# A change to a kernel

A Trainium2 kernel in raw Bass. Each change is traced through the code before it is run; then its result is given, and at the end why.

## The inputs

The reference program's inputs, by name, type and shape:

~~~text
L0_attn_u: float32 [4, 1024, 256]
L0_attn_Wq: float32 [256, 256]
L0_attn_bq: float32 [256]
L0_attn_Wk: float32 [256, 256]
L0_attn_bk: float32 [256]
L0_attn_Wv: float32 [256, 256]
L0_attn_bv: float32 [256]
L0_attn_ssm_k_kernel: float32 [256, 512]
L0_attn_ssm_k_D: float32 [256]
L0_attn_ssm_kernel: float32 [32, 512]
L0_attn_D: float32 [32]
L0_attn_Wo: float32 [256, 256]
L0_attn_bo: float32 [256]
L0_ffn_Wr: float32 [256, 8]
L0_ffn_W1: float32 [8, 256, 1024]
L0_ffn_W2: float32 [8, 1024, 256]
L0_c: float32 [4, 256]
L0_wmod: float32 [256, 1536]
~~~

## The kernel

This version passes the check below. Parts that the changes do not touch are left out, as marked.

~~~python
from contextlib import ExitStack, contextmanager
import numpy as np
import concourse.bass as bass
from concourse import mybir
ALU = mybir.AluOpType
ACT = mybir.ActivationFunctionType
AX = mybir.AxisListType
F32 = mybir.dt.float32
I32 = mybir.dt.int32
U32 = mybir.dt.uint32
F32R = mybir.dt.float32r
P = 128
B, L, D = 4, 1024, 256
TB = L // P
TILES = B * TB
DC = D // P
# ... lines 17 to 28 left out
OFFS = TAPS // P + 1
TOEP = OFFS * P
PAD = P + TAPS + P
E, F, TOPK = 8, 1024, 2
TOKENS = B * L
CAP = -(-TOKENS * TOPK * 5 // (4 * E))
# ... lines 35 to 45 stand in the diff
OUT_ROWS = TOKENS + CAP
LISTS = E * BLOCKS
REST = LISTS - BLOCKS
HALF_ROWS = TOKENS // 2
MAGIC = 12582912.0
FIRST, PAIR, LAST = range(GROUPS), range(GROUPS, 3 * GROUPS), range(GROUPS, 2 * GROUPS)
# ... lines 52 to 58 left out
RADIX, ROUNDS = 8, 10
# ... lines 60 to 66 left out
BANK = 512
ARENA = 27648
def constants():
# ... lines 70 to 76 left out
    token = (np.arange(B)[None, None, :] * L + np.arange(TB)[None, :, None] * P + p[:, None, None]).reshape(P, TILES)
    code = np.where(token < HALF_ROWS, token - HALF_ROWS, token - HALF_ROWS + 1)
    trash = TOKENS + (np.arange(LISTS)[None, :] % BLOCKS) * P + p[:, None] - HALF_ROWS
    table = np.concatenate([np.tile(np.arange(1, P + 1), (P, 1)), np.tile(np.arange(LISTS), (P, 1)), code, trash], axis=1)
    return {
        "dft": forward,
        "idft": np.ascontiguousarray(forward.T),
        "ident": np.eye(P, dtype=np.float32),
# ... lines 85 to 92 left out
class Chain:
    def __init__(self, eng, sem):
        self.eng, self.sem, self.base, self.n = eng, sem, 0, 0
    def link(self, instruction):
        self.n += 1
        instruction.then_inc(self.sem, 1)
        self.eng.wait_ge(self.sem, self.base + self.n)
# ... lines 100 to 107 left out
def adaln_block(nc, u, w_qkv, b_all, k_taps, kD, ssm, sD, w_out, Wr, W1, W2, cT, wmod, K, out):
    with ExitStack() as ctx:
        def sb(name, shape, dt=F32):
            return ctx.enter_context(nc.sbuf_tensor(name, shape, dt))
        def sem(name):
            return ctx.enter_context(nc.semaphore(name))
        qkv = sb("qkv", [P, TILES, WIDE])
        qkv_at = nc.sbuf_base - 4 * TILES * WIDE
        arena = sb("arena", [P, ARENA])
        arena_at = nc.sbuf_base - 4 * ARENA
        qkv_r = nc.alloc_sbuf_tensor_at("qkv_rounded", [P, TILES, WIDE], F32R, offset=qkv_at)
        arena_r = nc.alloc_sbuf_tensor_at("arena_rounded", [P, ARENA], F32R, offset=arena_at)
        ps = ctx.enter_context(nc.psum_tensor("ps", [P, 8, BANK], F32))
        def parts(name, start, shape):
            size = int(np.prod(shape[1:]))
            return parts_at(name, (start, start + size), shape)
        def parts_at(name, starts, shape):
            return [nc.alloc_sbuf_tensor_at(f"{name}_{part}", shape, F32R, offset=arena_at + 4 * start)
                    for start, part in zip(starts, ("high", "low"))]
# ... lines 127 to 157 left out
        kv_buf = [region(R1 + 2048 * i, 2048).rearrange("p (t j i) -> p t j i", t=TILES, i=NJ) for i in range(2)]
# ... lines 159 to 169 left out
        routing = region(MA0, 2048).rearrange("p (a t e) -> p a t e", a=8, t=TILES)
        logits, _, top_v, top_f, first, second, routed, slot_t = (routing[:, a] for a in range(8))
        both = routing[:, 4:6]
# ... lines 173 to 181 left out
        picked = region(T0 + 2048, 256).rearrange("p (t e) -> p t e", t=TILES)
        top_i = region(T0 + 2304, 256).bitcast(U32).rearrange("p (t e) -> p t e", t=TILES)
        gate_cols = region(T0 + 2816, 256).rearrange("p (r e b q) -> p r e b q", r=2, e=E, b=B)
        row_max, row_sum = (region(T0 + 2560 + TILES * i, TILES) for i in range(2))
        chosen = region(T0 + 2048, 512).rearrange("p (r t e) -> p r t e", r=2, t=TILES)
        slot = region(T0 + 2656, 64).rearrange("p (r t) -> p r t", r=2)
        slot_hi = region(T0 + 1280, 64).rearrange("p (r t) -> p r t", r=2)
        code_rest, after_half, unused = (region(T0 + start, LISTS) for start in (1408, 1536, 1616))
        table = region(T0 + 3584, P + 2 * LISTS + TILES)
# ... lines 191 to 198 stand in the diff
        code_of = [arena_r[:, start:start + TILES * REST].rearrange("p (t n) -> p t n", n=REST)
                   for start in (KK0 + TILES * BLOCKS, IT)]
        w_raw = [qkv[:, 16 * i:16 * i + 16, 0:D] for i in range(2)]
        w1_parts = [parts(f"w1_{i}", start, [P, DC * F]) for i, start in enumerate((R1, IT))]
        w2_parts = [arena_r[:, FT:FT + 4096].rearrange("p (a f d) -> p a f d", a=2, d=D),
                    qkv_r[:, 0:16, 2 * D:3 * D].rearrange("p (a f) d -> p a f d", a=2)]
        hid_parts = parts("hidden", KK0, [P, FC * BANK])
        xeT_parts = [[arena_r[:, R2 + 1024 * (2 * a + dc) + 256:R2 + 1024 * (2 * a + dc) + 768] for dc in range(DC)]
                     for a in range(2)]
        y_sb = [region(R2 + 1024 * i, D) for i in range(RING)]
        gate_rows, x_rows, prob_rows = (qkv[:, 16:16 + BLOCKS, lo:hi] for lo, hi in ((D, 2 * D), (2 * D, 3 * D), (3 * D, WIDE)))
        turned_marks = [region(R2 + 768 + 1024 * i, P) for i in range(2)]
        ident = sb("ident_sb", [P, P])
# ... lines 212 to 234 left out
        count = sb("count", [P, RADIX], F32R)
# ... lines 236 to 240 left out
        chain_v, chain_g = sem("vector_chain"), sem("gpsimd_chain")
        idle_set, x_half_in, var_half, std_half, shift_half, h_half, wmod_late_in = (
            sem(n) for n in ("idle_set", "x_half_in", "var_half", "std_half", "shift_half", "h_half", "wmod_late_in"))
        consts_in, c_in, w_qkv_in, kk_in, kD_in, ssm_in, wmod_in, bias_in, dft_in, idft_in = (
            sem(n) for n in ("consts_in", "c_in", "w_qkv_in", "kk_in", "kD_in", "ssm_in", "wmod_in",
                             "bias_in", "dft_in", "idft_in"))
        eps_set, exp_c, siluT_ready, modT_psum, modT_ready, mod_psum, mod_read, mod_ready, mod_out = (
            sem(n) for n in ("eps_set", "exp_c", "siluT_ready", "modT_psum", "modT_ready", "mod_psum", "mod_read",
                             "mod_ready", "mod_out"))
        ident_in, wo_in = sem("ident_in"), sem("wo_in")
        kkT_ready, kk_spec_psum, ssm_ready, ssm_out = (
            sem(n) for n in ("kkT_ready",
                             "kk_spec_psum", "ssm_ready", "ssm_out"))
        kk_copied, taps_ready = sem("kk_copied"), sem("taps_ready")
        x_in = [sem(f"x_in{i}") for i in range(2)]
        w_qkv_high, w_qkv_low, h_full_ready, hT_low = (
            sem(n) for n in ("w_qkv_high", "w_qkv_low", "h_full_ready", "hT_low"))
        var_ready, std_ready, x_shift_ready, h_ready, hT_psum, hT_high, qkv_psum, qkv_ready = (
            sem(n) for n in ("var_ready", "std_ready", "x_shift_ready", "h_ready", "hT_psum", "hT_high", "qkv_psum",
                             "qkv_ready"))
        spec_psum, spec_ready, parity_used, conv_psum, conv_ready = (
            sem(n) for n in ("spec_psum", "spec_ready", "parity_used", "conv_psum", "conv_ready"))
        k_turned = [sem(f"k_turned{i}") for i in range(2)]
        fold_ready = [sem(f"fold_ready{parity}") for parity in range(2)]
        toep_in = [sem(f"toep_in{i}") for i in range(2)]
        toep_high, toep_low, kv_ready, kv_high, kv_low, mix_psum, mix_read, mod_d_in = (
            sem(n) for n in ("toep_high", "toep_low", "kv_ready", "kv_high", "kv_low", "mix_psum", "mix_read", "mod_d_in"))
        x_again_in = [sem(f"x_again_in{i}") for i in range(2)]
        wo_ready, head_summed, yT_psum, yT_ready, attn_psum, x2_ready, var2_ready, std2_ready = (
            sem(n) for n in ("wo_ready", "head_summed", "yT_psum", "yT_ready", "attn_psum", "x2_ready",
                             "var2_ready", "std2_ready"))
        bo_ready, x_ready = sem("bo_ready"), sem("x_ready")
        shift_ready, norm2_ready, h2_psum, h2_ready, h2T_psum, h2T_ready, logit_psum, logit_ready = (
            sem(n) for n in ("shift_ready", "norm2_ready", "h2_psum", "h2_ready", "h2T_psum", "h2T_ready",
                             "logit_psum", "logit_ready"))
        ones_ready = sem("ones_ready")
        cand_ready, signs_ready = sem("cand_ready"), sem("signs_ready")
        h2_by_pool = sem("h2_by_pool")
        centred, exp_done, gate_ready, gateT_psum, count_ready, count_psum, slots_ready, slotT_psum = (
            sem(n) for n in ("centred", "exp_done", "gate_ready", "gateT_psum", "count_ready",
                             "count_psum", "slots_ready", "slotT_psum"))
        w_high, w_low, xeT_high, xeT_low, hid_high, hid_low = (
            sem(n) for n in ("w_high", "w_low", "xeT_high", "xeT_low", "hid_high", "hid_low"))
        waited, table_in, gates_out, rows_out, x2_out = (
            sem(n) for n in ("waited", "table_in", "gates_out", "rows_out", "x2_out"))
        mark_psum, mark_copied = sem("mark_psum"), sem("mark_copied")
        lanes_ready, codes_ready, code_psum, rest_copied, from_ready, to_ready = (
            sem(n) for n in ("lanes_ready", "codes_ready", "code_psum", "rest_copied", "from_ready", "to_ready"))
# ... lines 289 to 294 stand in the diff
        modT_ps = ps[:, 0, 0:4 * DC * B].rearrange("p (m c b) -> p m c b", m=4, c=DC)
        tile_view = qkv[:, :, :].rearrange("p (t b) n -> p t b n", b=B)
        def rows_of(b, lo, hi):
            return tile_view[:, :, bass.ds(b, 1), lo:hi].rearrange("p t o n -> p t (o n)")
        def mod_of(table, b, m, shape):
            return table[:, bass.ds(b, 1), m, :].to_broadcast(shape)
# ... lines 301 to 304 left out
        def backwards(v):
            last = v[:, v.shape[1] - 1:v.shape[1]]
            return bass.AP(last.tensor, last.offset, [last.ap[0], [-1, v.shape[1]]])
# ... lines 308 to 311 left out
        real, imag = slice(0, JR), slice(JR, JT)
# ... lines 313 to 316 left out
        def columns(unit):
            return slice(unit % 2 * COLS, unit % 2 * COLS + COLS)
        def join_parities(dst, src):
            even, odd = (parity_tiles(src, o) for o in range(2))
            nc.vector.tensor_tensor(dst[:, 0:JR // 2], even, odd, ALU.add)
            return nc.vector.tensor_tensor(dst[:, JR // 2:JR], even, odd, ALU.subtract)
# ... lines 323 to 331 left out
        def taps_of(unit):
            return (part[:, :, columns(unit)].unsqueeze(2).to_broadcast([P, JR, 2, COLS]) for part in (kk_real, kk_imag))
# ... lines 334 to 337 left out
        def real_difference(link):
            link(nc.vector.tensor_tensor(t0, t0, t1, ALU.subtract))
# ... lines 340 to 345 left out
        def folded_product(dve, link, unit):
            if unit >= 3:
                dve.wait_ge(conv_psum, CT * (unit - 2))
            for parity, op in enumerate((ALU.add, ALU.subtract)):
                for part, v in enumerate((t0, s_im)):
                    j = part * JP // 2
# ... lines 352 to 354 left out
        def w_piece(q, part, piece):
            if piece >= PIECES // 2:
                f = 2 * (piece - PIECES // 2)
                return w2_parts[q][:, part, f:f + 2]
            return w1_parts[q][part][:, PIECE * piece:PIECE * piece + PIECE].rearrange("p (s f) -> p s f", f=D)
        def raw_piece(q, piece):
            return w_raw[q][:, 2 * piece:2 * piece + 2]
        def at(pair, k):
            e, g = pair * 2 + k // GROUPS, k % GROUPS
            return e, g, pair * 2 * GROUPS + k, pair * 2 * BLOCKS + k // GROUPS * BLOCKS + FIRST_BLOCK[g], k // GROUPS * BLOCKS + FIRST_BLOCK[g]
        block = ctx.enter_context(nc.Block())
        @block.sync
        def _(sp):
# ... lines 368 to 372 left out
            sp.dma_start(ident[:], K["ident"]).then_inc(ident_in, 16)
# ... lines 374 to 382 left out
            for dst, name in ((sign, "sign"), (group_ones, "group_ones"),
# ... lines 384 to 386 left out
                sp.dma_start(dst[:], K[name]).then_inc(consts_in, 16)
# ... lines 388 to 460 left out
        def _(pool):
# ... lines 462 to 470 left out
            nc.gpsimd.tensor_tensor(wqkv_parts[0][1][:], wqkvT[:, 0], wqkv_parts[0][0][:].bitcast(F32),
                                    ALU.subtract).then_inc(w_qkv_low, 1)
            for b in range(B):
                for g in range(4):
                    high, low = (hT_parts[b % 2][a][:, g % 2, g // 2 * BANK:(g // 2 + 1) * BANK] for a in range(2))
                    pool.wait_ge(hT_high, 4 * b + g + 1)
                    nc.gpsimd.tensor_tensor(low, h_full[g % 2], high.bitcast(F32), ALU.subtract).then_inc(hT_low, 1)
# ... lines 478 to 481 left out
            with pool.Fori(0, HEADS // 2) as hh:
                for s in range(2):
                    h = hh * 2 + s
                    pool.wait_ge(toep_high, h + 1)
                    nc.gpsimd.tensor_tensor(toep_parts[s][1][:], backwards(toep_raw[s]), toep_parts[s][0][:].bitcast(F32),
                                            ALU.subtract).then_inc(toep_low, 1)
                    for g in range(4):
                        pool.wait_ge(kv_high, 4 * h + g + 1)
                        quarter = slice(512 * g, 512 * g + 512)
                        nc.gpsimd.tensor_tensor(kv_parts[s][1][:, quarter], kv_flat[s][:, quarter],
                                                kv_parts[s][0][:, quarter].bitcast(F32), ALU.subtract).then_inc(kv_low, 1)
            def weights_low(e, pieces):
                q = e % 2
                for piece in pieces:
                    pool.wait_ge(w_high, PIECES * e + piece + 1)
                    nc.gpsimd.tensor_tensor(w_piece(q, 1, piece), raw_piece(q, piece), w_piece(q, 0, piece).bitcast(F32),
                                            ALU.subtract).then_inc(w_low, 1)
# ... lines 499 to 544 left out
            for i in range(RING):
                pool.wait_ge(added[i], 16 * len(range(i, LISTS, RING)))
        @block.scalar
        def _(act):
            def copy(dst, src):
                return nc.scalar.activation(dst, src, ACT.Copy)
# ... lines 551 to 566 left out
            def h_high(b, pieces=range(4)):
                for g in pieces:
                    half, dc = g // 2, g % 2
                    act.wait_ge(h_full_ready, 4 * b + g + 1)
                    copy(hT_parts[b % 2][0][:, dc, half * BANK:(half + 1) * BANK], h_full[g % 2]).then_inc(hT_high, 1)
# ... lines 572 to 576 left out
            for dc in range(DC):
                copy(wqkv_parts[dc][0][:], wqkvT[:, dc]).then_inc(w_qkv_high, 1)
# ... lines 579 to 614 left out
            with act.Fori(0, HEADS // 2) as hh:
                for s in range(2):
# ... lines 617 to 619 left out
                    copy(toep_parts[s][0][:], backwards(toep_raw[s])).then_inc(toep_high, 1)
                    for g in range(4):
                        act.wait_ge(kv_ready, 4 * h + g + 1)
                        quarter = slice(512 * g, 512 * g + 512)
                        copy(kv_parts[s][0][:, quarter], kv_flat[s][:, quarter]).then_inc(kv_high, 1)
            def y_turned(b):
                for g in range(4):
                    act.wait_ge(yT_psum, 4 * b + g + 1)
                    copy(yT[:, g // 2, (g % 2) * BANK:(g % 2 + 1) * BANK], ps[:, g % 2]).then_inc(yT_ready, 1)
# ... lines 629 to 637 left out
            def h2_turned(b):
                for g in range(4):
                    half, dc = g // 2, g % 2
                    act.wait_ge(h2T_psum, 4 * b + g + 1)
                    nc.scalar.activation(h2T[b][:, dc, half * BANK:(half + 1) * BANK], ps[:, 2 + g % 2], ACT.Identity,
                                         scale=modT[:, 3, dc, b:b + 1], bias=modT[:, 1, dc, b:b + 1]).then_inc(h2T_ready, 1)
# ... lines 644 to 647 left out
            def h2_rows(n):
                b, m = ROWS_BY_POOL + n // 4, n % 4
                act.wait_ge(h2_psum, n + 1)
                copy(tile_view[:, 2 * m:2 * m + 2, b, 2 * D:3 * D],
                     ps[:, 6 + m % 2].rearrange("p (t d) -> p t d", t=2)).then_inc(h2_ready, 1)
            act.wait_ge(consts_in, 16 * 7)
            copy(group_ones_r, group_ones[:]).then_inc(ones_ready, 1)
# ... lines 655 to 665 left out
            def weights_high(e, q, pieces):
                for piece in pieces:
                    copy(w_piece(q, 0, piece), raw_piece(q, piece)).then_inc(w_high, 1)
# ... lines 669 to 679 left out
                        last = nc.scalar.activation(ps[:, (2, 4, 5)[i], 0:256], ps[:, 0, 0:256], ACT.Sign, scale=-1.0,
                                                    bias=cand[:, d:d + 1].bitcast(F32), accum_out=signs[:, d:d + 1])
                last.then_inc(signs_ready, 1)
                if n < PIECES:
                    h2_rows(n)
                    weights_high(0, 0, (n,))
# ... lines 686 to 692 stand in the diff
                    copy(xeT_parts[0][dc], ps[:, 6 + dc]).then_inc(xeT_high, 1)
            def groups(pair, ks):
                for k in ks:
                    e, g, n, kb, local = at(pair, k)
                    width = NB[g] * P
                    for f in range(FC):
                        act.wait_ge(hid_psum, FC * n + f + 1)
                        nc.scalar.activation(hid_parts[0][:, BANK * f:BANK * f + width], ps[:, f % 4, 0:width],
                                             ACT.Relu).then_inc(hid_high, 1)
                    if ks is not LAST or g < GROUPS - 1:
                        turned(n + 1)
                    if ks is not LAST:
                        kk = k // GROUPS + 1
                        pieces = (PIECES_OF_FIRST if ks is FIRST else PIECES_OF)[g]
# ... lines 707 to 709 left out
                    for t in range(NB[g]):
                        i = (local + t) % RING
                        act.wait_ge(ye_psum, kb + t + 1)
                        if ks is not FIRST or local + t >= RING:
                            act.wait_ge(added[i], (pair * (2 * BLOCKS // RING) + (local + t) // RING) * 16)
                        nc.scalar.activation(y_sb[i], ps[:, 4 + (local + t) % 2, D:2 * D], ACT.Copy,
                                             scale=prob_rows[:, FIRST_BLOCK[g] + t, bass.ds(e, 1)]).then_inc(ye_part, 1)
# ... lines 717 to 723 stand in the diff
            groups(PAIRS, LAST)
        @block.vector
        def _(dve):
            chain = Chain(dve, chain_v)
            link = chain.link
            def tt(o, a, b_, op):
                return nc.vector.tensor_tensor(o, a, b_, op)
# ... lines 731 to 764 left out
            def h_rows(b, pieces=range(4)):
                for g in pieces:
                    dc = g % 2
# ... lines 768 to 770 left out
                    nc.vector.tensor_scalar(h_full[g % 2], ps[:, g], modT[:, 2, dc, b:b + 1], modT[:, 0, dc, b:b + 1],
                                            ALU.mult, ALU.add).then_inc(h_full_ready, 1)
            def clamp(m):
# ... lines 774 to 776 left out
                link(tt(clamp_b[0:B, :], clamp_b[0:B, :], v, ALU.max))
                nc.vector.tensor_scalar_max(clamp_b[0:B, :], clamp_b[0:B, :], 0.25)
                link(nc.vector.tensor_scalar_add(clamp_a[0:B, :], clamp_a[0:B, :], -1.0))
                link(tt(v, clamp_a[0:B, :], clamp_b[0:B, :], ALU.mult))
# ... lines 781 to 789 left out
            def taps_joined():
# ... lines 791 to 793 left out
                for dst, part in ((kk_real, real), (kk_imag, imag)):
                    last = join_parities(dst.unsqueeze(2), kk_parity_view[:, part])
                link(last)
                dve.sem_inc(taps_ready, 1)
            def qkv_rows(b, t):
                dve.wait_ge(qkv_psum, TB * b + t + 1)
                bank = 4 + 2 * (t % 2)
# ... lines 801 to 842 left out
            tt(siluT[:], c_sb[:], c_exp[:], ALU.mult).then_inc(siluT_ready, 1)
# ... lines 844 to 854 left out
            tt(wqkv_parts[1][1][:], wqkvT[:, 1], wqkv_parts[1][0][:].bitcast(F32), ALU.subtract).then_inc(w_qkv_low, 1)
# ... lines 856 to 904 left out
            def products(h, s):
                for g in range(4):
                    tiles = slice(8 * g, 8 * g + 8)
                    k_i = qkv[:, tiles, bass.ds(h * NJ + 2 * D, NJ)].unsqueeze(2).to_broadcast([P, 8, NJ, NJ])
                    v_j = qkv[:, tiles, bass.ds(h * NJ + D, NJ)].unsqueeze(3).to_broadcast([P, 8, NJ, NJ])
                    tt(kv_buf[s][:, tiles], k_i, v_j, ALU.mult).then_inc(kv_ready, 1)
            def gate_and_sum(h, s):
                for g in range(4):
                    tiles = slice(8 * g, 8 * g + 8)
# ... lines 914 to 936 left out
            tt(bo_gated, bias[:, 3 * D:4 * D].unsqueeze(1).to_broadcast([P, B, D]), mod_d[:, :, 0, :], ALU.mult).then_inc(bo_ready, 1)
            gate_and_sum(HEADS - 2, 0)
            for b in range(B):
                tt(wo_gated[:, b], woT, mod_d[:, b, 0:1, :].to_broadcast([P, DC, D]), ALU.mult).then_inc(wo_ready, 1)
            gate_and_sum(HEADS - 1, 1)
            def add_bias(b):
                dve.wait_ge(bo_ready, 1)
                dve.wait_ge(x_again_in[b % 2], 16 * (b // 2 + 1))
                tt(x_again[b % 2], x_again[b % 2], bo_gated[:, b:b + 1, :].to_broadcast(ALL), ALU.add).then_inc(x_ready, 1)
            def residual(b):
# ... lines 947 to 949 left out
                tt(rows_of(b, D, 2 * D), att, x_again[b % 2], ALU.add).then_inc(x2_ready, 1)
# ... lines 951 to 967 left out
            def centre_logits(b):
# ... lines 969 to 973 left out
                tt(row, row, greatest.unsqueeze(2).to_broadcast(ROUTES), ALU.subtract).then_inc(centred, 1)
            def choose_experts(b):
# ... lines 976 to 992 left out
                for which, mask in ((lower, first), (total, second)):
                    last = tt(of_row(mask, b), ids, which.unsqueeze(2).to_broadcast(ROUTES), ALU.is_equal)
                link(last)
                gate, mark = of_row(picked, b), of_row(routed, b)
                link(tt(mark, of_row(first, b), of_row(second, b), ALU.add))
                link(tt(gate, prob, mark, ALU.mult))
                link(nc.vector.tensor_scalar_add(mark, mark, -1.0))
                for r in range(2):
                    last = tt(gate_cols[:, r, :, b].rearrange("p e q -> p q e"), gate[:, r::2], mark[:, r::2], ALU.add)
# ... lines 1002 to 1018 left out
            nc.vector.tensor_scalar(count[:], expert_id[:], 0.0, float(GATES // 2), ALU.mult, ALU.add)
# ... lines 1020 to 1025 left out
            for n in range(ROUNDS):
                for d in range(1, EXACT + 1):
                    last = nc.vector.tensor_scalar(junk[d - 1], gate_l, cand[:, d:d + 1].bitcast(F32), None, ALU.is_ge, ALU.add,
                                                   accum_out=count[:, d:d + 1])
                last.then_inc(count_ready, 1)
                link(tt(next_cand.bitcast(I32), cand[:].unsqueeze(1).to_broadcast(SQUARE),
# ... lines 1032 to 1037 left out
            link(tt(cand[:, 1:2], cand[:, 0:1], digit_int[:, RADIX * (ROUNDS - 1) + 1:RADIX * (ROUNDS - 1) + 2], ALU.add))
            nc.vector.tensor_scalar(junk[0], gate_l, cand[:, 1:2].bitcast(F32), None, ALU.is_ge, ALU.add,
                                    accum_out=count[:, 1:2]).then_inc(count_ready, 1)
# ... lines 1041 to 1043 left out
            link(tt(theta[:].bitcast(F32), reached[:, 0, 0:1], cand[:, 0:1].bitcast(F32), ALU.max))
            th = theta[:].bitcast(F32)
            nc.vector.tensor_scalar(is_gt, gate_l, th, None, ALU.is_gt, ALU.add, accum_out=count[:, 0:1])
            nc.vector.tensor_scalar(is_eq, gate_l, th, None, ALU.is_equal, ALU.add,
                                    accum_out=count[:, 1:2]).then_inc(count_ready, 1)
# ... lines 1049 to 1054 left out
            link(tt(scan, scan, keep, ALU.add))
# ... lines 1056 to 1058 left out
            for par in range(2):
                dst = slot_t.rearrange("p (q r b) e -> p q r b e", r=2, b=B)[:, :, par]
                src = ps[:, 2, par * P:(par + 1) * P].rearrange("p (e b q) -> p q b e", e=E, b=B)
                last = nc.vector.tensor_copy(dst, src)
            link(last)
            link(tt(chosen, slot_t.unsqueeze(1).to_broadcast([P, 2, TILES, E]), both, ALU.mult))
            link(nc.vector.tensor_reduce(slot, chosen, AX.X, ALU.add))
            link(nc.vector.tensor_scalar(slot_hi, slot, 1.0 / P, -(P + 1) / 2 / P, ALU.mult, ALU.add))
            link(nc.vector.tensor_scalar_add(slot_hi, slot_hi, MAGIC))
            nc.vector.tensor_scalar_add(slot_hi_ps, slot_hi, -MAGIC)
            link(nc.vector.tensor_scalar_add(slot_hi, slot_hi, -MAGIC))
# ... lines 1070 to 1081 stand in the diff
                    lanes = lane.unsqueeze(1).unsqueeze(1).to_broadcast(shape)
                    slots = slot_lo_ps[:, 1, 8 * c:8 * c + 8].rearrange("p (t o) -> p t o", o=2).unsqueeze(3).to_broadcast(shape)
                else:
                    dst, shape = lane_first[:, 8 * c:8 * c + 8], [P, 8, P]
                    lanes = lane.unsqueeze(1).to_broadcast(shape)
                    slots = slot_lo_ps[:, 0, 8 * c:8 * c + 8].unsqueeze(2).to_broadcast(shape)
                tt(dst, lanes, slots, ALU.is_equal).then_inc(lanes_ready, 1)
            def row_numbers(v, lo, hi):
                late, none = after_half[:, lo:hi], unused[:, lo:hi]
                nc.vector.tensor_scalar(late, v, 0.0, -1.0, ALU.is_gt, ALU.mult)
                link(nc.vector.scalar_tensor_tensor(none, v, 0.0, trash[:, lo:hi], ALU.is_equal, ALU.mult))
                nc.vector.scalar_tensor_tensor(from_row[:, lo:hi], v, float(HALF_ROWS), late, ALU.add, ALU.add).then_inc(from_ready, 1)
                link(tt(none, none, late, ALU.add))
                nc.vector.scalar_tensor_tensor(to_row[:, lo:hi], v, float(HALF_ROWS), none, ALU.add, ALU.add).then_inc(to_ready, 1)
            mark_blocks(code_0, slot_hi_ps[:, 0], 0, BLOCKS)
# ... lines 1097 to 1108 stand in the diff
                for dc in range(DC):
                    dve.wait_ge(xeT_high, DC * n + dc + 1)
                    tt(xeT_parts[1][dc], ps[:, 6 + dc], xeT_parts[0][dc].bitcast(F32), ALU.subtract).then_inc(xeT_low, 1)
            def rest_of_rows():
                dve.wait_ge(code_psum, 3)
                dve.wait_ge(rest_copied, 1)
                link(tt(code_rest[:, 0:REST], code_rest[:, 0:REST], ps[:, 3, 2 * P:2 * P + REST], ALU.add))
                row_numbers(code_rest[:, 0:REST], BLOCKS, LISTS)
            def groups(pair, ks):
                for k in ks:
                    e, g, n, kb, local = at(pair, k)
                    width = NB[g] * P
                    for f in range(FC):
                        dve.wait_ge(hid_high, FC * n + f + 1)
                        nc.vector.scalar_tensor_tensor(hid_parts[1][:, BANK * f:BANK * f + width], ps[:, f % 4, 0:width], 0.0,
                                                       hid_parts[0][:, BANK * f:BANK * f + width].bitcast(F32),
                                                       ALU.max, ALU.subtract).then_inc(hid_low, 1)
                    if ks is not LAST or g < GROUPS - 1:
                        turned(n + 1)
                    for t in range(NB[g]):
                        i, block = (local + t) % RING, FIRST_BLOCK[g] + t
                        dve.wait_ge(ye_part, kb + t + 1)
                        nc.vector.scalar_tensor_tensor(y_sb[i], ps[:, 4 + (local + t) % 2, 0:D], prob_rows[:, block, bass.ds(e, 1)],
                                                       y_sb[i], ALU.mult, ALU.add).then_inc(ye_sum, 1)
                        dve.wait_ge(ye_sum, kb + t + 1)
# ... lines 1134 to 1141 stand in the diff
                groups(pair, PAIR)
            groups(PAIRS, LAST)
        @block.tensor
        def _(pe):
            mm, transpose = nc.tensor.matmul, nc.tensor.transpose
            pe.wait_ge(idle_set, 1)
            for _ in range(5):
                mm(ps[:, 7, :], idle[:, 0:P], idle, start=True, stop=True)
            pe.wait_ge(siluT_ready, 1)
            pe.wait_ge(wmod_in, 16)
            def modulation_columns(i, w, lo):
                for dc in range(DC):
                    for c in range(DC):
                        last = mm(modT_ps[:, i, dc], w[:, c, lo + dc * P:lo + (dc + 1) * P], siluT[:, c, :],
# ... lines 1156 to 1159 left out
            def late_modulation():
# ... lines 1161 to 1164 left out
                for a in range(2):
                    for c in range(DC):
                        last = mm(ps[0:B, 1 + a, :], siluT[:, c, :], wmod_b[:, c, a * BANK:(a + 1) * BANK],
                                  start=c == 0, stop=c == DC - 1)
                    last.then_inc(mod_psum, 1)
            def taps_spectrum():
# ... lines 1171 to 1173 left out
                for j in range(JP):
                    for parity in range(2):
                        for c in range(parity, CT, 2):
                            last = mm(ps[:, j, parity * D:(parity + 1) * D], dft[:, c, j * P:(j + 1) * P], kkT[:, c, :],
# ... lines 1178 to 1180 left out
            def h_transposes(b, pieces=range(4)):
# ... lines 1182 to 1189 left out
                for g in pieces:
                    half, dc = g // 2, g % 2
                    if b >= 1:
                        pe.wait_ge(h_full_ready, 4 * (b - 1) + g + 1)
                    for t in range(4):
                        last = transpose(ps[:, g, t * P:(t + 1) * P],
                                         x_buf[b % 2][:, half * 4 + t, dc * P:(dc + 1) * P], ident[:])
                    last.then_inc(hT_psum, 1)
            def qkv_products(b, tiles):
                pe.wait_ge(hT_low, 4 * b + 2 * (tiles[0] // (TB // 2)) + 2)
                for tb in tiles:
                    bank = 4 + 2 * (tb % 2)
                    if b >= 1 or tb >= 2:
                        pe.wait_ge(qkv_ready, TB * b + tb - 1)
                    in_order = slice(tb * P, (tb + 1) * P)
                    every_other = slice(tb // 2 * 2 * P + tb % 2, tb // 2 * 2 * P + 2 * P, 2)
                    for lo, hi, times in ((0, 512, in_order), (512, 768, every_other)):
                        for dc in range(DC):
                            for i, (a, x) in enumerate(PASSES):
                                last = mm(ps[:, bank + lo // BANK, 0:hi - lo], hT_parts[b % 2][a][:, dc, times],
                                          wqkv_parts[dc][x][:, lo:hi], start=dc == 0 and i == 0, stop=dc == DC - 1 and i == 2)
# ... lines 1211 to 1214 left out
            for _ in range(FILL_FIRST):
                mm(ps[:, 7, :], idle[:, 0:P], idle, start=True, stop=True)
# ... lines 1217 to 1272 left out
            with pe.Fori(0, HEADS // 2) as hh:
                for s in range(2):
                    h = hh * 2 + s
                    pe.wait_ge(toep_low, h + 1)
                    for g in range(4):
# ... lines 1278 to 1280 left out
                        for o in range(OFFS):
                            lo = max(2 * g, o)
# ... lines 1283 to 1292 left out
            def y_transposes(b):
                for g in range(4):
# ... lines 1295 to 1299 left out
                    for t in range(4):
                        tb = (g % 2) * 4 + t
                        last = transpose(ps[:, g % 2, t * P:(t + 1) * P],
                                         tile_view[:, tb, b, (g // 2) * P:(g // 2 + 1) * P], ident[:])
                    last.then_inc(yT_psum, 1)
            def attention_out(b):
# ... lines 1306 to 1311 left out
                for tb in range(TB):
                    for cc in range(DC):
                        last = mm(ps[:, 4 + tb // 2, (tb % 2) * D:(tb % 2 + 1) * D], yT[:, cc, tb * P:(tb + 1) * P],
                                  wo_gated[:, b, cc, :], start=cc == 0, stop=cc == DC - 1)
                last.then_inc(attn_psum, 1)
            def h2_transposes(b):
                if 1 <= b < B - 1:
                    pe.wait_ge(logit_ready, b)
                for g in range(4):
                    half, dc = g // 2, g % 2
                    if dc == 0:
# ... lines 1323 to 1325 left out
                    for t in range(4):
                        last = transpose(ps[:, 2 + g % 2, t * P:(t + 1) * P],
                                         tile_view[:, half * 4 + t, b, 2 * D + dc * P:2 * D + (dc + 1) * P], ident[:])
                    last.then_inc(h2T_psum, 1)
            def router(b):
                for tb in range(TB):
                    if tb % 4 == 0:
                        pe.wait_ge(h2T_ready, 4 * b + tb // 2 + 2)
                    for cc in range(DC):
                        last = mm(ps[:, LOGIT_BANK[b], tb * E:(tb + 1) * E], h2T[b][:, cc, tb * P:(tb + 1) * P], wr_sb[:, cc, :],
# ... lines 1336 to 1348 left out
            for par in range(2):
                cols = gate_cols[:, par].rearrange("p e b q -> p (e b q)")
                last = transpose(ps[:, 0, par * P:(par + 1) * P], cols, ident[:])
            last.then_inc(gateT_psum, 1)
            def rows_back(n):
# ... lines 1354 to 1356 left out
                for t in range(2):
                    for dc in range(DC):
                        last = transpose(ps[:, 6 + m % 2, t * D + dc * P:t * D + (dc + 1) * P],
                                         h2T[b][:, dc, (2 * m + t) * P:(2 * m + t + 1) * P], ident[:])
# ... lines 1361 to 1363 left out
            for n in range(ROUNDS):
                pe.wait_ge(signs_ready, n + 1)
                mm(ps[:, 1, 0:RADIX], half_ones, signs[:], start=True, stop=False)
                pe.wait_ge(count_ready, n + 1)
                mm(ps[:, 1, 0:RADIX], group_ones_r, count[:], start=False, stop=True).then_inc(count_psum, 1)
# ... lines 1369 to 1371 left out
            mm(ps[:, 1, 0:4], group_ones_r, count[:, 0:4], start=True, stop=True).then_inc(count_psum, 1)
            pe.wait_ge(count_ready, ROUNDS + 2)
            mm(ps[:, 1, 4:6], group_before[:], count[:, 0:2].bitcast(F32), start=True, stop=False)
            mm(ps[:, 1, 5:6], group_ones[:], count[:, 0:1].bitcast(F32), start=False, stop=False)
            mm(ps[:, 1, 4:6], ident[:], slot_base[:].to_broadcast([P, 2]), start=False, stop=True).then_inc(count_psum, 1)
            pe.wait_ge(slots_ready, 1)
# ... lines 1378 to 1387 stand in the diff
                pe.wait_ge(mark_copied, k + 1)
                transpose(ps[:, bank, 2 * P:2 * P + width], turned_marks[k % 2][0:width, :], ident[0:width, 0:width]).then_inc(code_psum, 1)
            def of_first(t):
                return lane_first[:, t]
# ... lines 1392 to 1401 stand in the diff
                for dc in range(DC):
                    for t in range(NB[g]):
                        last = transpose(ps[:, 6 + dc, t * P:(t + 1) * P],
                                         x_rows[:, FIRST_BLOCK[g] + t, dc * P:(dc + 1) * P], ident[:])
                last.then_inc(xeT_psum, 1)
            def groups(pair, ks):
                for k in ks:
                    e, g, n, kb, local = at(pair, k)
                    q, width = k // GROUPS % 2, NB[g] * P
                    if g == 0:
                        pe.wait_ge(w_low, PIECES * (e + 1) - (PIECES // 2 if ks is FIRST else 0))
                    pe.wait_ge(xeT_low, DC * (n + 1))
# ... lines 1414 to 1422 stand in the diff
                            pe.wait_ge(from_ready, 2)
                        for dc in range(DC):
                            for i, (a, x) in enumerate(PASSES):
                                last = mm(ps[:, f % 4, 0:width], w1_parts[q][a][:, dc * F + f * P:dc * F + (f + 1) * P],
                                          xeT_parts[x][dc][:, 0:width],
                                          start=dc == 0 and i == 0, stop=dc == DC - 1 and i == 2)
                        last.then_inc(hid_psum, 1)
                    if ks is not LAST or g < GROUPS - 1:
# ... lines 1431 to 1436 stand in the diff
                            pe.wait_ge(ye_sum, kb + t - 1)
                        for f in range(FC):
                            if t == 0:
                                pe.wait_ge(hid_low, FC * n + f + 1)
                            high, low = (part[:, BANK * f + t * P:BANK * f + (t + 1) * P] for part in hid_parts)
                            mm(ps[:, bank].rearrange("p (a d) -> p a d", a=2), high, w2_parts[q][:, :, f], start=f == 0, stop=False)
# ... lines 1443 to 1459 stand in the diff
            groups(PAIRS, LAST)
def kernel(**inputs):
    import concourse.bacc as bacc
    from concourse.bass_utils import run_bass_kernel_spmd
    nc = bacc.Bacc("TRN2", target_bir_lowering=False, num_devices=1)
    arrays, args, tables = {}, [], {}
# ... lines 1466 to 1483 left out
    for name, a in laid_out.items():
        a = np.ascontiguousarray(a)
        arrays[f"in_{name}"] = a
        args.append(nc.dram_tensor(f"in_{name}", a.shape, mybir.dt.from_np(a.dtype), kind="ExternalInput").ap())
    for name, a in constants().items():
        arrays[f"const_{name}"] = a
        tables[name] = nc.dram_tensor(f"const_{name}", a.shape, mybir.dt.from_np(a.dtype), kind="ExternalInput").ap()
# ... lines 1491 to 1494 left out
~~~

## The check

Each version is built for the chip and then run in the instruction-level simulator with its race detector on. The run must end, and the outputs must be finite and agree with the reference within bounds. A version can fail by a data race, a semaphore race, a deadlock, NaN or inf, wrong values, a read of memory that it has not written, or a refusal by the build. The simulator fills memory that was never written with NaN and refuses most reads of bytes that still belong to an earlier tile. The race detector takes semaphore waits and drains, with what follows from them, as order. Queue order serves between TensorE's matmuls and transposes, except in the row-tile case below; on another engine it does not order a compute instruction's write after an earlier compute instruction's read, whatever the distance. It also counts as data races, when nothing orders them, two engines on one PSUM bank and 32-partition quadrant, reads included; two matmuls from different row tiles of one tiling mode into one bank and quadrant; and two Pool instructions in which different Q7 cores both read or both write the same 16 partitions, the cores being counted from each operand's start partition. A wait on an engine's compute instruction covers its earlier compute instructions. Most reads of SBUF or PSUM bytes last written under another tensor's name are refused, padding included.

## Change 1, to the kernel above

~~~diff
--- before.py
+++ after.py
@@ -35,11 +35,12 @@
 SLOTS = E * CAP
 FC = F // P
 BLOCKS = CAP // P
-NB = (4, 3, 3)
+NB = (3, 4, 3)
 GROUPS = len(NB)
 FIRST_BLOCK = tuple(sum(NB[:g]) for g in range(GROUPS))
 RING = 4
-FILL_FIRST, FILL_HEADS, FILL_EXPERTS = 4, 24, 4
+EARLY = (NB[0] - 1) * P
+FILL_FIRST, FILL_HEADS, FILL_EXPERTS = 4, 24, (2, 1)
 PAIRS = (E - 2) // 2
 WIDE = 3 * D + E
 ROW = 2 * D + E
@@ -191,8 +192,8 @@
         lane, block_id, code, trash = (table[:, lo:hi] for lo, hi in (
             (0, P), (P, P + LISTS), (P + LISTS, P + LISTS + TILES), (P + LISTS + TILES, P + 2 * LISTS + TILES)))
         from_row, to_row = (region(T0 + 3904 + LISTS * i, LISTS).bitcast(U32) for i in range(2))
-        slot_hi_ps, slot_lo_ps = (ps[:, 3, 64 * i:64 * i + 64].rearrange("p (r t) -> p r t", r=2) for i in range(2))
-        code_ps = ps[:, 3, 128:128 + TILES]
+        slot_hi_ps, slot_lo_ps = (ps[:, 4, 64 * i:64 * i + 64].rearrange("p (r t) -> p r t", r=2) for i in range(2))
+        code_ps = ps[:, 4, 128:128 + TILES]
         lane_first = arena_r[:, IT:IT + 4096].rearrange("p (t n) -> p t n", n=P)
         lane_second = qkv_r[:, 16:32, 0:D].rearrange("p t (o n) -> p t o n", n=P)
         code_0 = arena_r[:, KK0:KK0 + TILES * BLOCKS].rearrange("p (t n) -> p t n", n=BLOCKS)
@@ -289,6 +290,7 @@
         w_in = [sem(f"w_in{i}") for i in range(2)]
         xe_in = [sem(f"xe_in{g}") for g in range(GROUPS)]
         first_in = [sem(f"first_in{j}") for j in range(NB[0])]
+        early_psum, early_high = sem("early_psum"), sem("early_high")
         xeT_psum, hid_psum, ye_psum, ye_part, ye_sum, ye_ready = (
             sem(n) for n in ("xeT_psum", "hid_psum", "ye_psum", "ye_part", "ye_sum", "ye_ready"))
         added = [sem(f"added{i}") for i in range(RING)]
@@ -686,7 +688,7 @@
             act.wait_ge(h2_by_pool, ROWS_BY_POOL)
             for k, width in enumerate((BLOCKS, REST)):
                 act.wait_ge(mark_psum, k + 1)
-                copy(turned_marks[k][0:width, :], ps[0:width, 4 + k, 0:P]).then_inc(mark_copied, 1)
+                copy(turned_marks[k][0:width, :], ps[0:width, 5 * k, 0:P]).then_inc(mark_copied, 1)
             def turned(n):
                 for dc in range(DC):
                     act.wait_ge(xeT_psum, n + 1)
@@ -717,7 +719,12 @@
                     if ks is FIRST and g == 0:
                         act.wait_ge(mark_psum, 3)
                         copy(turned_marks[0][0:REST, :], ps[0:REST, 3, 0:P]).then_inc(mark_copied, 1)
-            turned(0)
+            act.wait_ge(early_psum, 1)
+            for dc in range(DC):
+                copy(xeT_parts[0][dc][:, 0:EARLY], ps[:, 6 + dc, 0:EARLY]).then_inc(early_high, 1)
+            act.wait_ge(xeT_psum, 1)
+            for dc in range(DC):
+                copy(xeT_parts[0][dc][:, EARLY:EARLY + P], ps[:, 1 + dc, 0:P]).then_inc(xeT_high, 1)
             groups(0, FIRST)
             with act.Fori(0, PAIRS) as pair:
                 groups(pair, PAIR)
@@ -1070,12 +1077,18 @@
             nc.vector.tensor_copy(code_ps, code)
             link(nc.vector.scalar_tensor_tensor(slot_lo_ps, slot_hi, -float(P), slot, ALU.mult, ALU.add))
             def mark_blocks(dst, slots, lo, hi):
-                shape = [P, TILES, hi - lo]
+                shape = [P, dst.shape[1], hi - lo]
                 link(tt(dst, block_id[:, lo:hi].unsqueeze(1).to_broadcast(shape), slots.unsqueeze(2).to_broadcast(shape),
                         ALU.is_equal))
             def mark_codes(dst, numbers, lo, hi):
-                shape = [P, TILES, hi - lo]
+                shape = [P, dst.shape[1], hi - lo]
                 tt(dst, dst.bitcast(F32), numbers.unsqueeze(2).to_broadcast(shape), ALU.mult).then_inc(codes_ready, 1)
+            def rest_blocks(c):
+                tiles = slice(8 * c, 8 * c + 8)
+                mark_blocks(code_of[0][:, tiles], slot_hi_ps[:, 0, tiles], BLOCKS, LISTS)
+            def rest_codes(c):
+                tiles = slice(8 * c, 8 * c + 8)
+                mark_codes(code_of[0][:, tiles], code_ps[:, tiles], BLOCKS, LISTS)
             def mark_lanes(r, c):
                 if r:
                     dst, shape = lane_second[:, 4 * c:4 * c + 4], [P, 4, 2, P]
@@ -1097,12 +1110,17 @@
             mark_codes(code_0, code_ps, 0, BLOCKS)
             for c in range(4):
                 mark_lanes(0, c)
-            mark_blocks(code_of[0], slot_hi_ps[:, 0], BLOCKS, LISTS)
+            rest_blocks(0)
+            rest_blocks(1)
             dve.wait_ge(code_psum, 1)
-            row_numbers(ps[:, 4, 2 * P:2 * P + BLOCKS], 0, BLOCKS)
-            mark_codes(code_of[0], code_ps, BLOCKS, LISTS)
-            for c in range(4):
-                mark_lanes(1, c)
+            row_numbers(ps[:, 0, 2 * P:2 * P + BLOCKS], 0, BLOCKS)
+            rest_codes(0)
+            rest_codes(1)
+            for c in (2, 3):
+                rest_blocks(c)
+                rest_codes(c)
+            mark_lanes(1, 0)
+            mark_lanes(1, 1)
             dve.wait_ge(code_psum, 2)
             nc.vector.tensor_copy(code_rest[:, 0:REST], ps[:, 5, 2 * P:2 * P + REST]).then_inc(rest_copied, 1)
             def turned(n):
@@ -1134,8 +1152,17 @@
                         tt(y_sb[i], y_sb[i], gate_rows[:, block], ALU.mult).then_inc(ye_ready, 1)
                     if ks is FIRST and g == 0:
                         rest_of_rows()
+            for dc in range(DC):
+                dve.wait_ge(early_high, dc + 1)
+                high, low = (part[dc][:, 0:EARLY] for part in xeT_parts)
+                tt(low, ps[:, 6 + dc, 0:EARLY], high.bitcast(F32), ALU.subtract)
+            for dc in range(DC):
+                dve.wait_ge(xeT_high, dc + 1)
+                high, low = (part[dc][:, EARLY:EARLY + P] for part in xeT_parts)
+                tt(low, ps[:, 1 + dc, 0:P], high.bitcast(F32), ALU.subtract).then_inc(xeT_low, 1)
+            mark_lanes(1, 2)
+            mark_lanes(1, 3)
             mark_blocks(code_of[1], slot_hi_ps[:, 1], BLOCKS, LISTS)
-            turned(0)
             mark_codes(code_of[1], code, BLOCKS, LISTS)
             groups(0, FIRST)
             with dve.Fori(0, PAIRS) as pair:
@@ -1378,10 +1405,10 @@
             for par in range(2):
                 last = transpose(ps[:, 2, par * P:(par + 1) * P], rank[:, par * P:(par + 1) * P], ident[:])
             last.then_inc(slotT_psum, 1)
-            def mark_rows(bank, codes, lanes, width, by_chunk):
+            def mark_rows(bank, codes, lanes, width, chunk_ready=None, before=0):
                 for t in range(TILES):
-                    if by_chunk and t % 8 == 0:
-                        pe.wait_ge(lanes_ready, t // 8 + 1)
+                    if chunk_ready is not None and t % 8 == 0:
+                        pe.wait_ge(chunk_ready, before + t // 8 + 1)
                     end = mm(ps[0:width, bank, 0:P], codes[:, t], lanes(t), start=t == 0, stop=t == TILES - 1)
                 end.then_inc(mark_psum, 1)
             def turn_back(k, bank, width):
@@ -1392,10 +1419,9 @@
             def of_second(t):
                 return lane_second[:, t // 2, t % 2]
             pe.wait_ge(codes_ready, 1)
-            mark_rows(4, code_0, of_first, BLOCKS, True)
-            turn_back(0, 4, BLOCKS)
-            pe.wait_ge(codes_ready, 2)
-            mark_rows(5, code_of[0], of_first, REST, False)
+            mark_rows(0, code_0, of_first, BLOCKS, lanes_ready)
+            turn_back(0, 0, BLOCKS)
+            mark_rows(5, code_of[0], of_first, REST, codes_ready, 1)
             turn_back(1, 5, REST)
             def transpose_rows(e, g):
                 pe.wait_ge(xe_in[g], 16 * NB[g] * (e if g == 0 else e + 1))
@@ -1414,9 +1440,6 @@
                     for f in range(FC):
                         if f >= 4:
                             pe.wait_ge(hid_low, FC * n + f - 3)
-                        if ks is FIRST and g == 0 and f == 3:
-                            pe.wait_ge(lanes_ready, 8)
-                            pe.wait_ge(codes_ready, 2)
                         if ks is FIRST and g == 1 and f == 1:
                             turn_back(2, 3, REST)
                         if ks is FIRST and g == 1 and f == 3:
@@ -1431,6 +1454,8 @@
                         transpose_rows(e + (g + 1) // GROUPS, (g + 1) % GROUPS)
                     if ks is FIRST and g == 0:
                         pe.wait_ge(w_low, PIECES)
+                        pe.wait_ge(lanes_ready, 8)
+                        pe.wait_ge(codes_ready, 6)
                     for t in range(NB[g]):
                         bank = 4 + (local + t) % 2
                         if ks is not FIRST or local + t >= 2:
@@ -1443,17 +1468,19 @@
                             last = mm(ps[:, bank, 0:D], low, w2_parts[q][:, 0, f], start=False, stop=f == FC - 1)
                         last.then_inc(ye_psum, 1)
                     if ks is FIRST and g == 0:
-                        pe.wait_ge(lanes_ready, 8)
-                        pe.wait_ge(codes_ready, 3)
-                        mark_rows(3, code_of[1], of_second, REST, False)
+                        mark_rows(3, code_of[1], of_second, REST)
+            def fill(count):
+                for _ in range(count):
+                    mm(ps[:, 0, :], lane_second[:, 0, 0], lane_second[:, 0:2].rearrange("p t o n -> p t (o n)"), start=True, stop=True)
+            pe.wait_ge(lanes_ready, 5)
             for t in range(NB[0]):
                 pe.wait_ge(first_in[t], 16)
                 for dc in range(DC):
-                    last = transpose(ps[:, 6 + dc, t * P:(t + 1) * P], x_rows[:, t, dc * P:(dc + 1) * P], ident[:])
-            last.then_inc(xeT_psum, 1)
-            pe.wait_ge(lanes_ready, 5)
-            for _ in range(FILL_EXPERTS):
-                mm(ps[:, 0, :], lane_second[:, 0, 0], lane_second[:, 0:2].rearrange("p t o n -> p t (o n)"), start=True, stop=True)
+                    turned = ps[:, 6 + dc, t * P:(t + 1) * P] if t < NB[0] - 1 else ps[:, 1 + dc, 0:P]
+                    last = transpose(turned, x_rows[:, t, dc * P:(dc + 1) * P], ident[:])
+                if t >= NB[0] - 2:
+                    last.then_inc(xeT_psum if t == NB[0] - 1 else early_psum, 1)
+                    fill(FILL_EXPERTS[t - NB[0] + 2])
             groups(0, FIRST)
             with pe.Fori(0, PAIRS) as pair:
                 groups(pair, PAIR)
~~~

### Trace

**1. The hunks in order.**
- Constants: `NB = (3, 4, 3)`, so `FIRST_BLOCK` is (0, 3, 7). `EARLY` = 2·128 = 256. `FILL_EXPERTS` = (2, 1).
- `slot_hi_ps`, `slot_lo_ps`, `code_ps`: bank 3 to bank 4.
- New semaphores `early_psum`, `early_high`. `first_in` has 3 entries.
- ACT: mark copies read banks 0 and 5 instead of 4 and 5. `turned(0)` becomes an early half (banks 6, 7) and a late half (banks 1, 2).
- DVE: `code_of[0]` is built in four chunks of 8 tiles. `row_numbers` reads bank 0. `mark_lanes(1, 2)`, `mark_lanes(1, 3)` and `code_of[1]` move after the xeT low parts.
- PE: `mark_rows` takes a semaphore and offset. First marks go to bank 0. The wait at f == 3 moves before the ye loop. Fills are interleaved with transposes, the last block going to banks 1 and 2.

**2. Block arithmetic.** CAP = 4096·2·5/32 = 1280, BLOCKS = 10, and 3+4+3 = 10. LISTS = 80, REST = 70. Group 0 is 384 wide: 256 early plus 128 late at `EARLY:EARLY + P`. The `xeT_parts` entries are 512 wide, so group 1 with 4 blocks fits exactly. Each expert still has 10 blocks, so `kb`, `local` and the ring indices stay continuous. `(pair * 5 + (local + t) // 4) * 16` depends on `pair` and `local + t` only. The gather loops are left out; the printed lines index `xe_in` by `16 * NB[g]`.

**3. Counts of `codes_ready`.** `mark_codes(code_0)` gives 1. `rest_codes(0)` to `rest_codes(3)` give 2, 3, 4, 5. `code_of[1]` gives 6. PE waits `before + t // 8 + 1` with before = 1: t = 0 waits 2, t = 8 waits 3, t = 16 waits 4, t = 24 waits 5. Each matches the chunk it reads. `lanes_ready`: four from r = 0, then 5 to 8. PE's second marking needs no lane wait, because the first already waited for 4. `mark_rows(3, ...)` has no wait inside, but 8 and 6 are awaited before the ye loop on the same queue.

**4. Chunk shapes and operands.** `code_of[0][:, tiles]` is [P, 8, 70], and `shape` now takes `dst.shape[1]` = 8. `slot_hi_ps[:, 0, tiles]` is [P, 8] and broadcasts to it. One tensor input is in PSUM and the other in SBUF, within the Trainium skill's PSUM rule of at most one PSUM tensor input per VectorE instruction. The in-place multiply follows a `link`, which waits for the mark.

**5. Does bank 4 collide with anyone while it holds the slots?** ACT's `Sign` activations write banks 2, 4, 5. PE waits `signs_ready` n + 1 each round before the matmul that raises `count_psum`. The last-round digits and all later DVE work depend on that result. The DVE waits on `count_psum` are in left-out lines. ACT's later `h2_rows` use banks 6, 7 and its mark copies banks 0, 5. PE no longer marks into bank 4. Its next write there is ye, t = 0, behind `pe.wait_ge(lanes_ready, 8)` and `pe.wait_ge(codes_ready, 6)`. DVE's last read of bank 4 is `mark_blocks(code_of[1], slot_hi_ps[:, 1], ...)`, before increment 6. The final `mark_codes` reads `code` in SBUF. Closed.

**6. Bank 0.** ACT reads `ps[:, 0, 0:256]` in the rounds; PE has awaited the last `signs_ready` before `mark_rows(0, ...)`. ACT's mark copy waits `mark_psum` 1, and `turn_back(0, 0, BLOCKS)` waits `mark_copied` 1 before writing columns 256:266. DVE reads them after `code_psum` 1. Could the first fill hit bank 0 during `row_numbers`? It stands after `pe.wait_ge(lanes_ready, 5)`. Increment 5 is `mark_lanes(1, 0)`, later in DVE's program than `row_numbers`, and a wait on it covers the earlier instructions. In between PE uses bank 5 only.

**7. Bank 5.** ACT copies after `mark_psum` 2, `turn_back(1, 5, REST)` waits `mark_copied` 2, and DVE's `code_rest` copy waits `code_psum` 2. PE's next write there is ye, t = 1, with no `ye_sum` wait for local + t < 2. The `codes_ready` 6 wait covers the copy, which is earlier on DVE.

**8. The two-part transposes.** Blocks 0 and 1 go to banks 6, 7; at t = 1 `early_psum` is raised and two fills run. Block 2 goes to banks 1, 2, then `xeT_psum` is raised and one fill runs. ACT reads bank 6 then 7 after `early_psum`; DVE reads bank 6 after `early_high` 1 and bank 7 after 2, by which time ACT has left each. PE meanwhile touches only banks 0, 1, 2. The late part repeats this with `xeT_high` on banks 1, 2. Putting the block in banks 6, 7 would have collided; the banks chosen do not. ACT's earlier reads of 6, 7 in `h2_rows` precede `mark_copied` 2, which PE awaited.

**9. Were banks 1 and 2 free?** Bank 2's slot transposes are read by DVE before `slot_t`'s `link`, and bank 1's counts are consumed in that stretch also. `lanes_ready` 5 covers both. After that increment no printed DVE line reads bank 1 or 2 before the `xeT_high` waits. Hidden matmuls for f = 1, 2 write them after `pe.wait_ge(xeT_low, 2)`. `xeT_low` rises only on the late subtractions, twice, and these cover the earlier two. So the count remains DC per group, and `turned(1)` with `xeT_high` 3 and `xeT_psum` 2 still fits.

**10. Bank 3 without its f == 3 wait.** It no longer holds slots. `mark_rows(3, ...)` follows ye t = 0, which awaited `hid_low` 1 to 8, so the readers of f = 3 and f = 7 are finished. `turn_back(2, 3, REST)` at g = 1, f = 1 waits `mark_copied` 3. The f = 3 write waits `from_ready` 2, raised after `rest_of_rows` has added bank 3 into `code_rest`.

**11. SBUF reuse.** `code_of[1]` at IT overlaps `lane_first`. Its `mark_blocks` is after `dve.wait_ge(code_psum, 2)`, hence after `mark_rows(5, ...)` has read the lanes. `hid_parts` at KK0 overlap `code_0` and `code_of[0]`; ACT writes them after `hid_psum` 1, later on PE than both markings. The fills read `lane_second[:, 0:2]`, written by `mark_lanes(1, 0)` as rows 0 to 3, under `qkv_r`. `mark_lanes(1, 2)` and `(1, 3)` write rows 8 to 15. `w_raw[1]` shares these bytes; the printed `mark_rows(3)` reads the lanes later than the fills do, so the load's left-out guard for that read also covers the fills. Whether `xeT_parts` touch `table` depends on left-out bases, but `trash` and `from_row` in that region stay live through group 0.

**12. Can the new order cycle?** DVE now waits for the gathered rows before lanes 7, 8 and code 6. PE needs only lanes 5 and `first_in` for its transposes, and the gathers' numbers come from `from_ready` 1, already raised. ACT needs `early_psum`, then `xeT_psum`. PE then runs f = 0 to 3, waits `hid_low` 1 at f = 4, which DVE reaches after code 6. PE's ye waits are already satisfiable. Earlier, ACT waits `mark_psum` 2 while DVE waits only `code_psum` 1, which needs `mark_copied` 1. No cycle in the printed lines.

**13. Weighing.** No fault is met. The riskiest access is DVE's late reading of bank 4 for `mark_lanes(1, 3)` and `code_of[1]` against PE's first ye matmul. It is closed by `pe.wait_ge(lanes_ready, 8)` and `pe.wait_ge(codes_ready, 6)`. The remaining doubt is in left-out gather and load waits. The forecast is a pass.

Verdict before the run: it passes the check (chance of passing: 88 in 100).

### Result

The version passed the check. It also gave the right result on a Trainium2 chip.

## Why change 1 passed

A near version failed with a data race:

~~~text
PsumBankConflict: PSUM bank conflict (core 0): PE WRITE(ps) and the earlier DVE READ(ps) both use PSUM bank 3, partitions 0-31, and nothing orders them: the earlier instruction is DVE instruction #1002 and engine PE is only synchronized with DVE instructions through #1001.
Prior Instruction I-3663 : DVE TensorTensor out=[dt.float32r@arena_rounded_50_set+12288:[[27648, 128], [1, 2240]]] in=[dt.float32@arena_set+27274:[[27648, 128], [0, 32], [1, 70]], dt.float32@ps_set+1568:[[4096, 128], [1, 32], [0, 70]]] op=AluOpType.is_equal  update:S[vector_chain]++1
[cut]
~~~

From that version to this one (the hunks that bear on the fault; 6 others are left out):

~~~diff
--- before.py
+++ after.py
@@ -193,6 +193,6 @@
             (0, P), (P, P + LISTS), (P + LISTS, P + LISTS + TILES), (P + LISTS + TILES, P + 2 * LISTS + TILES)))
         from_row, to_row = (region(T0 + 3904 + LISTS * i, LISTS).bitcast(U32) for i in range(2))
-        slot_hi_ps, slot_lo_ps = (ps[:, 3, 64 * i:64 * i + 64].rearrange("p (r t) -> p r t", r=2) for i in range(2))
-        code_ps = ps[:, 3, 128:128 + TILES]
+        slot_hi_ps, slot_lo_ps = (ps[:, 4, 64 * i:64 * i + 64].rearrange("p (r t) -> p r t", r=2) for i in range(2))
+        code_ps = ps[:, 4, 128:128 + TILES]
         lane_first = arena_r[:, IT:IT + 4096].rearrange("p (t n) -> p t n", n=P)
         lane_second = qkv_r[:, 16:32, 0:D].rearrange("p t (o n) -> p t o n", n=P)
@@ -1161,4 +1161,6 @@
                 high, low = (part[dc][:, EARLY:EARLY + P] for part in xeT_parts)
                 tt(low, ps[:, 1 + dc, 0:P], high.bitcast(F32), ALU.subtract).then_inc(xeT_low, 1)
+            mark_lanes(1, 2)
+            mark_lanes(1, 3)
             mark_blocks(code_of[1], slot_hi_ps[:, 1], BLOCKS, LISTS)
             mark_codes(code_of[1], code, BLOCKS, LISTS)
@@ -1439,7 +1441,4 @@
                         if f >= 4:
                             pe.wait_ge(hid_low, FC * n + f - 3)
-                        if ks is FIRST and g == 0 and f == 3:
-                            pe.wait_ge(lanes_ready, 8)
-                            pe.wait_ge(codes_ready, 5)
                         if ks is FIRST and g == 1 and f == 1:
                             turn_back(2, 3, REST)
@@ -1456,4 +1455,6 @@
                     if ks is FIRST and g == 0:
                         pe.wait_ge(w_low, PIECES)
+                        pe.wait_ge(lanes_ready, 8)
+                        pe.wait_ge(codes_ready, 6)
                     for t in range(NB[g]):
                         bank = 4 + (local + t) % 2
@@ -1468,7 +1469,9 @@
                         last.then_inc(ye_psum, 1)
                     if ks is FIRST and g == 0:
-                        pe.wait_ge(lanes_ready, 8)
-                        pe.wait_ge(codes_ready, 6)
                         mark_rows(3, code_of[1], of_second, REST)
+            def fill(count):
+                for _ in range(count):
+                    mm(ps[:, 0, :], lane_second[:, 0, 0], lane_second[:, 0:2].rearrange("p t o n -> p t (o n)"), start=True, stop=True)
+            pe.wait_ge(lanes_ready, 5)
             for t in range(NB[0]):
                 pe.wait_ge(first_in[t], 16)
~~~

The easiest place to break is the PSUM bank of `slot_hi_ps`, which DVE reads as late as `mark_blocks(code_of[1], slot_hi_ps[:, 1], ...)`, after the xeT low parts. In the near version the slots lay in bank 3. The refused read is at ps element 1568 = 3·512 + 32, which is `slot_hi_ps[:, 1]`. The PE write is likely the hidden matmul at f == 3. Before it PE waited for `xeT_low`, `lanes_ready` 8 and `codes_ready` 5, all raised before that read, which agrees with order only through #1001. Increment 6 came after it.

Here the slots lie in bank 4, which no hidden matmul uses. PE's first later write there is the ye matmul, t = 0, behind `pe.wait_ge(lanes_ready, 8)` and `pe.wait_ge(codes_ready, 6)`. Increment 6 belongs to `mark_codes(code_of[1], code, ...)`, after the read on DVE, and a wait on it covers earlier DVE instructions.

The kernel before the change could keep the slots in bank 3 because `mark_blocks(code_of[1], ...)` stood before `turned(0)`, so `pe.wait_ge(xeT_low, ...)` covered it.

The deciding rule is in the check and the message: two engines on one bank and 32-partition quadrant need an order. The Trainium skill's PSUM page states the same collision for the chip.

The trace in hindsight. The forecast was right. Step 5 decided it: it names DVE's last read of bank 4 and the waits for 8 and 6 before ye, t = 0. Step 10 closes bank 3, which no longer holds slots. Steps 2, 5, 11 and 12 rested partly on left-out lines: the gather loops, DVE's `count_psum` waits, the guard on the `w_raw[1]` load with the region bases, and the lines between those printed. The simulator pass settles these for the check. The right result on the chip shows a sound run there, not each order.

To carry over. When a late read of a PSUM bank is moved behind the handoff another engine already waits for, check that the wait before that engine's next write to the bank counts an increment raised after the read.
